# Earlier first LayerNorm for the next group, exchanged roles of two PSUM banks, and fewer split-precision experts

A Trainium2 kernel in raw Bass, reviewed for correctness before it was run.

## The reference

~~~python
import numpy as np
import jax
import jax.numpy as jnp
def _softmax(x, axis=-1):
    return jax.nn.softmax(x, axis=axis)
def _gelu(x):
    return jax.nn.gelu(x, approximate=True)
def _silu(x):
    return jax.nn.silu(x)
def _sigmoid(x):
    return jax.nn.sigmoid(x)
def _layernorm(x, axis=-1, eps=1e-05):
    m = jnp.mean(x, axis=axis, keepdims=True)
    v = jnp.var(x, axis=axis, keepdims=True)
    return (x - m) / jnp.sqrt(v + eps)
def _scatter_add(tgt, idx, src, axis=0):
    return tgt.at[idx].add(src)
def _segment_sum(src, seg, n):
    return jax.ops.segment_sum(src, seg, n)
kernel_name = 'mk_adaln_d1_jaxref_r8_52db2d'
def setup_inputs(seed: int=0):
    np.random.seed(seed)
    _w = jnp.asarray
    def _L0_attn_setup():
        import jax, jax.numpy as jnp
        import numpy as np
        B, S, HID, NH = (4, 512, 128, 16)
        D = HID // NH
        EPS = 1e-05
        def _delta_scan(q, k, v, beta):
            vsum = v.sum(-1)
            qs = jnp.moveaxis(q, 1, 0)
            ks_ = jnp.moveaxis(k, 1, 0)
            vs = jnp.moveaxis(vsum, 1, 0)
            bs = jnp.moveaxis(beta, 1, 0)
            def step(h, inp):
                q_t, k_t, vsum_t, beta_t = inp
                h = h * beta_t[..., None, None]
                h = h + (k_t * vsum_t[..., None])[:, :, None, :]
                o_t = jnp.einsum('bhj,bhjk->bhk', q_t, h)
                return (h, o_t)
            h0 = jnp.zeros((q.shape[0], q.shape[2], D, D), dtype=q.dtype)
            _, o = jax.lax.scan(step, h0, (qs, ks_, vs, bs))
            return jnp.moveaxis(o, 0, 1)
        key = jax.random.key(seed)
        ks = jax.random.split(key, 8)
        x = jax.random.normal(ks[0], (B, S, HID), dtype=jnp.float32)
        sc = 0.03
        Wq = jax.random.normal(ks[1], (HID, HID), dtype=jnp.float32) * sc
        Wk = jax.random.normal(ks[2], (HID, HID), dtype=jnp.float32) * sc
        Wv = jax.random.normal(ks[3], (HID, HID), dtype=jnp.float32) * sc
        Wbeta = jax.random.normal(ks[4], (HID, NH), dtype=jnp.float32) * sc
        b_beta = jnp.full((NH,), 0.9, dtype=jnp.float32)
        Wo = jax.random.normal(ks[5], (HID, HID), dtype=jnp.float32) * sc
        b_o = jnp.zeros((HID,), dtype=jnp.float32)
        ln_g = jnp.ones((HID,), dtype=jnp.float32)
        ln_b = jnp.zeros((HID,), dtype=jnp.float32)
        return {'x': x, 'Wq': Wq, 'Wk': Wk, 'Wv': Wv, 'Wbeta': Wbeta, 'b_beta': b_beta, 'Wo': Wo, 'b_o': b_o, 'ln_g': ln_g, 'ln_b': ln_b}
    _L0_attn_in = _L0_attn_setup()
    def _L0_ffn_setup():
        import jax, jax.numpy as jnp
        import numpy as np
        E = 8
        K = 2
        C = 128
        F = 256
        EPS = 1e-05
        key = jax.random.key(seed)
        ks = jax.random.split(key, 6)
        x = jax.random.normal(ks[0], (2, 128, C), dtype=jnp.float32)
        ln_gamma = 1.0 + 0.02 * jax.random.normal(ks[1], (C,), dtype=jnp.float32)
        ln_beta = 0.02 * jax.random.normal(ks[2], (C,), dtype=jnp.float32)
        gate_w = jax.random.normal(ks[3], (E, C), dtype=jnp.float32) / np.sqrt(C)
        w1 = jax.random.normal(ks[4], (E, F, C), dtype=jnp.float32) / np.sqrt(C)
        w2 = jax.random.normal(ks[5], (E, C, F), dtype=jnp.float32) / np.sqrt(F)
        return {'x': x, 'ln_gamma': ln_gamma, 'ln_beta': ln_beta, 'gate_w': gate_w, 'w1': w1, 'w2': w2}
    _L0_ffn_in = _L0_ffn_setup()
    _L0_c = _w((lambda *s: np.random.randn(*s).astype(np.float32) * 0.05)(8, 128))
    _L0_wmod = _w((lambda *s: np.random.randn(*s).astype(np.float32) * 0.05)(128, 6 * 128) * 128 ** (-0.5))
    _d = {'L0_attn_x': _L0_attn_in['x'], 'L0_attn_Wq': _L0_attn_in['Wq'], 'L0_attn_Wk': _L0_attn_in['Wk'], 'L0_attn_Wv': _L0_attn_in['Wv'], 'L0_attn_Wbeta': _L0_attn_in['Wbeta'], 'L0_attn_b_beta': _L0_attn_in['b_beta'], 'L0_attn_Wo': _L0_attn_in['Wo'], 'L0_attn_b_o': _L0_attn_in['b_o'], 'L0_attn_ln_g': _L0_attn_in['ln_g'], 'L0_attn_ln_b': _L0_attn_in['ln_b'], 'L0_ffn_ln_gamma': _L0_ffn_in['ln_gamma'], 'L0_ffn_ln_beta': _L0_ffn_in['ln_beta'], 'L0_ffn_gate_w': _L0_ffn_in['gate_w'], 'L0_ffn_w1': _L0_ffn_in['w1'], 'L0_ffn_w2': _L0_ffn_in['w2'], 'L0_c': _L0_c, 'L0_wmod': _L0_wmod}
    _x0 = _d['L0_attn_x']
    _d['L0_attn_x'] = jax.random.normal(jax.random.fold_in(jax.random.key(seed), 1), (8, 1024, 128), dtype=_x0.dtype)
    del _x0
    return _d
def reference(L0_attn_x, L0_attn_Wq, L0_attn_Wk, L0_attn_Wv, L0_attn_Wbeta, L0_attn_b_beta, L0_attn_Wo, L0_attn_b_o, L0_attn_ln_g, L0_attn_ln_b, L0_ffn_ln_gamma, L0_ffn_ln_beta, L0_ffn_gate_w, L0_ffn_w1, L0_ffn_w2, L0_c, L0_wmod):
    def _L0_attn_ref(x, Wq, Wk, Wv, Wbeta, b_beta, Wo, b_o, ln_g, ln_b):
        import jax, jax.numpy as jnp
        import numpy as np
        B, S, HID, NH = (4, 512, 128, 16)
        D = HID // NH
        EPS = 1e-05
        def _delta_scan(q, k, v, beta):
            vsum = v.sum(-1)
            qs = jnp.moveaxis(q, 1, 0)
            ks_ = jnp.moveaxis(k, 1, 0)
            vs = jnp.moveaxis(vsum, 1, 0)
            bs = jnp.moveaxis(beta, 1, 0)
            def step(h, inp):
                q_t, k_t, vsum_t, beta_t = inp
                h = h * beta_t[..., None, None]
                h = h + (k_t * vsum_t[..., None])[:, :, None, :]
                o_t = jnp.einsum('bhj,bhjk->bhk', q_t, h)
                return (h, o_t)
            h0 = jnp.zeros((q.shape[0], q.shape[2], D, D), dtype=q.dtype)
            _, o = jax.lax.scan(step, h0, (qs, ks_, vs, bs))
            return jnp.moveaxis(o, 0, 1)
        b, s, hid = x.shape
        residual = x
        q = (x @ Wq).reshape(b, s, NH, D)
        k = (x @ Wk).reshape(b, s, NH, D)
        v = (x @ Wv).reshape(b, s, NH, D)
        beta = jax.nn.sigmoid(x @ Wbeta + b_beta)
        o = _delta_scan(q, k, v, beta).reshape(b, s, hid)
        out = o @ Wo + b_o
        y = residual + out
        mu = y.mean(-1, keepdims=True)
        var = ((y - mu) ** 2).mean(-1, keepdims=True)
        return ln_g * (y - mu) * jax.lax.rsqrt(var + EPS) + ln_b
    def _L0_ffn_ref(x, ln_gamma, ln_beta, gate_w, w1, w2):
        import jax, jax.numpy as jnp
        import numpy as np
        E = 8
        K = 2
        C = 128
        F = 256
        EPS = 1e-05
        B, T, Cc = x.shape
        xf = x.reshape(-1, Cc)
        mu = jnp.mean(xf, axis=-1, keepdims=True)
        var = jnp.var(xf, axis=-1, keepdims=True)
        rn = (xf - mu) * jax.lax.rsqrt(var + EPS) * ln_gamma + ln_beta
        logits = rn @ gate_w.T
        probs = jax.nn.softmax(logits, axis=-1)
        rw, sel = jax.lax.top_k(probs, K)
        comb = jnp.sum(jax.nn.one_hot(sel, E, dtype=xf.dtype) * rw[..., None], axis=1)
        h = jax.nn.gelu(jnp.einsum('nc,efc->enf', xf, w1), approximate=False)
        y = jnp.einsum('enf,ecf->enc', h, w2)
        out = jnp.einsum('enc,ne->nc', y, comb)
        return out.reshape(B, T, Cc)
    x = L0_attn_x
    mod = (_silu(L0_c) @ L0_wmod).reshape(L0_c.shape[0], 6, 1, -1)
    sa, ca, ga, sb, cb, gb = (mod[:, 0], mod[:, 1], mod[:, 2], mod[:, 3], mod[:, 4], mod[:, 5])
    ga = (2 * (ga >= 0) - 1) * jnp.maximum(jnp.abs(ga), 0.25)
    gb = (2 * (gb >= 0) - 1) * jnp.maximum(jnp.abs(gb), 0.25)
    h = _layernorm(x, axis=-1) * (1 + ca) + sa
    x = x + ga * _L0_attn_ref(h, L0_attn_Wq, L0_attn_Wk, L0_attn_Wv, L0_attn_Wbeta, L0_attn_b_beta, L0_attn_Wo, L0_attn_b_o, L0_attn_ln_g, L0_attn_ln_b)
    h = _layernorm(x, axis=-1) * (1 + cb) + sb
    x = x + gb * _L0_ffn_ref(h, L0_ffn_ln_gamma, L0_ffn_ln_beta, L0_ffn_gate_w, L0_ffn_w1, L0_ffn_w2)
    return x
_drawn_inputs = setup_inputs
def setup_inputs(seed=0):
    import zlib
    import numpy as np
    out = dict(_drawn_inputs(seed))
    spreads = {'L0_attn_b_beta': (0.8999999761581421, 0.6),
     'L0_attn_b_o': (0.0, 0.296),
     'L0_attn_ln_g': (1.0, 0.2),
     'L0_attn_ln_b': (0.0, 0.296)}
    factors = {'L0_attn_Wbeta': 24.495, 'L0_ffn_ln_gamma': 200.0, 'L0_ffn_ln_beta': 198.925}
    for name, (base, spread) in spreads.items():
        noise = np.random.default_rng([zlib.crc32(name.encode()), seed]).standard_normal(out[name].shape)
        drawn = base * np.exp(spread * noise) if base else spread * noise
        out[name] = jnp.asarray(drawn.astype(out[name].dtype))
    for name, factor in factors.items():
        out[name] = (out[name] * factor).astype(out[name].dtype)
    return out
~~~

## The kernel before

This version passed the check below.

Parts that the change does not touch are left out, as marked.

~~~python
from contextlib import ExitStack
import concourse.bass as bass
from concourse import mybir
F32 = mybir.dt.float32
F32R = mybir.dt.float32r
U32 = mybir.dt.uint32
ALU = mybir.AluOpType
ACT = mybir.ActivationFunctionType
AX_X = mybir.AxisListType.X
P = 128
TILES = 4
TOK = TILES * P
EPS = 1e-5
GATE_FLOOR = 0.25
EXP_SQUARINGS = 2
SPLIT = (0, 1, 3, 5)
class Group:
    def __init__(self, b, k):
        self.b, self.k = b, k
    def __add__(self, n):
        return Group(self.b, self.k + n)
    def __sub__(self, n):
        return Group(self.b, self.k - n)
    @property
    def slot(self):
        return self.k % 2
    @property
    def number(self):
        return 2 * self.b + self.k
    @property
    def batch(self):
        return self.b + self.k // 2
def exists(group):
    return not isinstance(group.b, int) or group.number >= 0
def nth(group, per, n):
    return (2 * per) * group.b + (per * group.k + n)
def turn(group, by=16):
    return by * group.b + by * (group.k // 2 + 1)
def adaln_moe_kernel(nc, x, cT, wmod, wq, wk, wv, wbeta, b_beta, wo, vectors, gateT,
                     w1T, w2T, out):
    GROUPS = x.shape[0]
    BATCHES = cT.shape[1]
    HEADS = wbeta.shape[1]
    D = P // HEADS
    E = gateT.shape[1]
    assert GROUPS == 2 * BATCHES and E == 8
    with ExitStack() as ctx:
        def sb(name, shape, dt=F32):
            return ctx.enter_context(nc.sbuf_tensor(name, shape, dt))
        def psum(name, shape):
            return ctx.enter_context(nc.psum_tensor(name, shape, F32))
        def sem(name):
            return ctx.enter_context(nc.semaphore(name))
        up_ps = psum("up_ps", [P, 3, TOK])
        down_ps = psum("down_ps", [P, 2, TOK])
        ps0 = psum("ps0", [P, TOK])
        ps1 = psum("ps1", [P, TOK])
        ps2 = psum("ps2", [P, TOK])
        W2_SPLIT = max(SPLIT) + 1
        ident = sb("ident", [P, P])
        minus_half = sb("minus_half", [P, TILES])
# ... lines 62 to 73 left out
        Q, K, V, BETA, OUT = range(5)
# ... lines 75 to 95 left out
        row_cols = sb("row_cols", [P, BATCHES, 4])
        scale_h = sb("scale_h", [P, BATCHES])
        rows = sb("rows", [P, BATCHES, 4, P])
        SCALE_A, SHIFT_A, SCALE_B, SHIFT_B = range(4)
# ... lines 100 to 105 left out
        ln1_nmr = sb("ln1_nmr", [P, TILES])
        n1_tm = sb("n1_tm", [P, TOK])
        h_cm = sb("h_cm", [P, TOK])
        h_hi = sb("h_hi", [P, TOK], F32R)
        h_lo = sb("h_lo", [P, TOK], F32R)
        beta_tanh = sb("beta_tanh", [P, TOK])
        beta_cm = sb("beta_cm", [P, TOK])
        vsum_cm = sb("vsum_cm", [P, TOK])
        kv_cm = sb("kv_cm", [P, TOK])
        state_cm = sb("state_cm", [P, 2, TOK])
        o_cm = sb("o_cm", [P, TOK])
        o_hi = sb("o_hi", [P, TOK], F32R)
        o_lo = sb("o_lo", [P, TOK], F32R)
        z_cm = sb("z_cm", [P, TOK])
        xb_tm = sb("xb_tm", [P, 2, TOK])
        lnz_bn = sb("lnz_bn", [P, TILES, 6])
        lnz_mv = sb("lnz_mv", [P, TILES, 2])
        lnz_ve = sb("lnz_ve", [P, TILES])
        lnz_r = sb("lnz_r", [P, TILES])
        lnz_neg = sb("lnz_neg", [P, TILES])
        lnz_nmr = sb("lnz_nmr", [P, TILES])
        nz_tm = sb("nz_tm", [P, TOK])
        nza_tm = sb("nza_tm", [P, TOK])
        x2_tm = sb("x2_tm", [P, 4 * TOK])
# ... lines 130 to 202 left out
        n1_done = sem("n1_done")
        n1_turned = sem("n1_turned")
        h_done = sem("h_done")
        h_hi_done = sem("h_hi_done")
        h_lo_done = sem("h_lo_done")
        beta_ps_done = sem("beta_ps_done")
        v_ps_done = sem("v_ps_done")
        k_ps_done = sem("k_ps_done")
        q_ps_done = sem("q_ps_done")
        beta_tanh_done = sem("beta_tanh_done")
        vsum_done = sem("vsum_done")
        beta_done = sem("beta_done")
        kv_done = sem("kv_done")
        scan_done = sem("scan_done")
        o_done = sem("o_done")
# ... lines 218 to 221 left out
        xb_done = sem("xb_done")
        z_turned = sem("z_turned")
        lnz_bn_done = sem("lnz_bn_done")
        lnz_mv_done = sem("lnz_mv_done")
        lnz_ve_done = sem("lnz_ve_done")
        lnz_r_done = sem("lnz_r_done")
        lnz_neg_done = sem("lnz_neg_done")
        lnz_nmr_done = sem("lnz_nmr_done")
        nz_done = sem("nz_done")
        nza_done = sem("nza_done")
        x2_done = sem("x2_done")
# ... lines 233 to 277 left out
        gated_turned = sem("gated_turned")
        out_done = sem("out_done")
        block = ctx.enter_context(nc.Block())
        def run(engine, slot):
# ... lines 282 to 296 left out
        def tile(t):
            return slice(t * P, (t + 1) * P)
        def tiles_of(rows):
            return lambda t: rows[:, tile(t)]
        CHUNKS = 2 * E
        UP_BANK = [0, 1, 2] * 5 + [1]
        def chunk_before(c):
            for back in range(1, CHUNKS):
                if UP_BANK[(c - back) % CHUNKS] == UP_BANK[c]:
                    return (c - back) % CHUNKS, int(c < back)
        split_before = [sum(e < n for e in SPLIT) for n in range(E + 1)]
        NS = len(SPLIT)
        def first_of_all(g):
            return isinstance(g.b, int) and g.number == 0
        def has_next(g):
            return not (isinstance(g.b, int) and g.number + 1 >= GROUPS)
        def row_of(which, g, tiles=None):
            batch = g.batch
# ... lines 315 to 319 left out
            return rows[:, at, which, :].broadcast_to([P, TILES, P])
        def batch_col(cols_of_batches, g):
            batch = g.batch
            return cols_of_batches[:, batch:batch + 1] if isinstance(batch, int) \
# ... lines 324 to 333 left out
        def gb_of(g):
            return batch_col(gates[:, 1, :], g)
        @block.sync
        def _(sp):
# ... lines 338 to 355 left out
            def slot(s, experts, late, early):
                if s == 1 and early and has_next(early) and not first_of_all(early):
                    load_x(early + 1)
                if s == 0 and experts:
# ... lines 360 to 367 left out
            def store(g):
                sp.wait_ge(out_done, nth(g, 1, 1))
                settle(sp)
                sp.dma_start(out[g.number], out_tm[:, g.slot, :]).then_inc(stored[g.slot], 16)
# ... lines 372 to 376 left out
        def _(pool):
# ... lines 378 to 395 left out
            def shift(g, mv, neg, neg_done, r, r_done, nmr, nmr_done):
# ... lines 397 to 400 left out
                nc.gpsimd.tensor_tensor(nmr[:], neg[:], r[:], ALU.mult).then_inc(nmr_done, 1)
            def ln1_scales(g):
                rstd(g, ln1_mv, ln1_mv_done, ln1_ve, ln1_ve_done, ln1_r, ln1_r_done, n1_done)
                shift(g, ln1_mv, ln1_neg, ln1_neg_done, ln1_r, ln1_r_done, ln1_nmr, ln1_nmr_done)
# ... lines 405 to 420 left out
            def slot(s, experts, late, early):
                if experts and s == 0 and exists(experts - 1):
                    add_expert(experts - 1, E - 1)
                if late:
                    if s == 0:
                        rstd(late, lnz_mv, lnz_mv_done, lnz_ve, lnz_ve_done, lnz_r, lnz_r_done, nz_done)
                        shift(late, lnz_mv, lnz_neg, lnz_neg_done, lnz_r, lnz_r_done, lnz_nmr, lnz_nmr_done)
                    if s == 2:
                        rstd(late, ln2_mv, ln2_mv_done, ln2_ve, ln2_ve_done, ln2_r, ln2_r_done, n2_done)
                        shift(late, ln2_mv, ln2_neg, ln2_neg_done, ln2_r, ln2_r_done, ln2_nmr, ln2_nmr_done)
                if early and s == 1:
                    pool.wait_ge(h_hi_done, nth(early, 1, 1))
                    if exists(early - 1):
                        pool.wait_ge(q_ps_done, nth(early - 1, 1, 1))
                    nc.gpsimd.tensor_tensor(h_lo[:], h_cm[:], h_hi[:].bitcast(F32), ALU.subtract)\
                        .then_inc(h_lo_done, 1)
                if experts:
                    if s == 0:
                        spread(experts, 0)
                    elif s == 1:
                        spread(experts, 1)
                        spread(experts, 2)
                    elif s < 7:
                        spread(experts, s + 1)
                    if s >= 2:
                        add_expert(experts, s - 1)
                if late and s == 4:
                    rstd(late, ln3_mv, ln3_mv_done, ln3_ve, ln3_ve_done, ln3_r, ln3_r_done, logits_scaled)
                if early:
                    if s == (7 if first_of_all(early) else 5):
                        if first_of_all(early):
                            pool.wait_ge(rows_done, 1)
                        elif first_of_all(early - 2):
                            pool.wait_ge(rows_done, BATCHES)
                        if exists(early - 2):
                            pool.wait_ge(x2_done, nth(early - 2, 1, 1))
                        settle(pool)
                        nc.gpsimd.tensor_tensor(by_tile(xb_tm[:, early.slot, :]), by_tile(x_tm[:, early.slot, :]),
                                                row_of(SHIFT_A, early, TILES), ALU.add).then_inc(xb_done, 1)
                    if s == 5 and first_of_all(early):
                        pool.wait_ge(w2_hi_done, 1)
                        nc.gpsimd.tensor_tensor(w2_lo[:], w2[:, 0:W2_SPLIT], w2_hi[:].bitcast(F32), ALU.subtract)\
                            .then_inc(w2_split, 1)
                    if s == 6 and has_next(early):
                        ln1_scales(early + 1)
            ln1_scales(Group(0, 0))
            run(pool, slot)
            add_expert(Group(BATCHES - 1, 1), E - 1)
        @block.scalar
        def _(act):
            act.dma_start(cols[:, 1:6], vectors).then_inc(s_weights["cols"], 16)
            act.dma_start(cols[:, 0:1], b_beta.rearrange("(h o) -> h o", o=1).broadcast_to([HEADS, D]))\
                .then_inc(s_weights["cols"], 16)
            act.dma_start(gate[:], gateT).then_inc(s_weights["gate"], 16)
            act.wait_ge(consts, 5)
            nc.scalar.activation(table_warm[:], minus_half[:], ACT.Gelu)
            act.wait_ge(s_weights["c"], 16)
            nc.scalar.activation(c_tanh[:], c_sb[:], ACT.Tanh, scale=0.5).then_inc(silu_tanh_done, 1)
            def first_norm(g):
                act.wait_ge(ln1_nmr_done, nth(g, 1, 1))
                if exists(g - 1):
                    act.wait_ge(n1_turned, nth(g - 1, 1, 1))
                normalize(n1_tm, tiles_of(x_tm[:, g.slot, :]), ln1_r, ln1_nmr, n1_done)
            def normalize(dst, src, r, nmr, done):
                for t in range(TILES):
                    ins = nc.scalar.activation(dst[:, tile(t)], src(t), ACT.Identity, scale=r[:, t:t + 1],
                                               bias=nmr[:, t:t + 1])
                ins.then_inc(done, 1)
            def gelu(g, e):
                for f in range(2):
                    c = 2 * e + f
                    act.wait_ge(up_done, nth(g, CHUNKS, c + 1))
                    if f == 0:
                        if e >= 2:
                            act.wait_ge(down_done, nth(g, E, e - 1))
                        elif exists(g - 1):
                            act.wait_ge(down_done, nth(g - 1, E, e + 7))
                    if e in SPLIT:
                        nc.scalar.activation(gelu_hi[:, e % 2, f, :], up_ps[:, UP_BANK[c], :], ACT.Gelu)\
                            .then_inc(gelu_hi_done, 1)
                    nc.scalar.activation(gelu_cm[:, e % 2, f, :], up_ps[:, UP_BANK[c], :], ACT.Gelu)\
                        .then_inc(gelu_done, 1)
            def gate_sum(g):
# ... lines 504 to 506 left out
                settle(act)
                nc.scalar.activation(gated_cm[:], sum_cm[:, g.slot, :], ACT.Copy, scale=gb_of(g))\
                    .then_inc(gated_done, 1)
            def copy_rows(b):
                act.wait_ge(rows_ps_done, b + 1)
                nc.scalar.activation(rows[:, b].rearrange("p w c -> p (w c)"), row_bank(b), ACT.Copy)\
                    .then_inc(rows_done, 1)
            def slot(s, experts, late, early):
                if late and first_of_all(late) and s < BATCHES - 1:
                    copy_rows(s + 1)
                if s == 7 and late:
                    act.wait_ge(root_done, nth(late, 1, 1))
                    for n in range(EXP_SQUARINGS):
                        if n:
                            act.wait_ge(squared, nth(late, EXP_SQUARINGS, n))
                        elif exists(late - 1):
                            act.wait_ge(exp_sum_done, nth(late - 1, 1, 1))
                        nc.scalar.activation(powers[:, n + 1], powers[:, n], ACT.Square).then_inc(squared, 1)
                if experts and s == 0:
                    act.wait_ge(comb_turned, nth(experts, 1, 1))
                    if exists(experts - 1):
                        act.wait_ge(row_loaded, nth(experts - 1, 16, 16))
                    nc.scalar.activation(comb_em[:], ps2[0:E * TILES, 0:P], ACT.Copy).then_inc(comb_em_done, 1)
                if experts and s < 7:
                    gelu(experts, s + 1)
                if s == 7 and late:
                    gelu(late, 0)
                if late and s == 1:
                    act.wait_ge(lnz_nmr_done, nth(late, 1, 1))
                    if exists(late - 1):
                        act.wait_ge(nza_done, nth(late - 1, 1, 1))
                    normalize(nz_tm, tiles_of(ps0), lnz_r, lnz_nmr, nz_done)
                if late and s == 3:
                    act.wait_ge(ln2_nmr_done, nth(late, 1, 1))
                    if exists(late - 1):
                        act.wait_ge(n2c_done, nth(late - 1, 1, 1))
                    settle(act)
                    normalize(n2_tm, lambda t: x2_of(late, t * P, P), ln2_r, ln2_nmr, n2_done)
                if early and s == 7 and has_next(early):
                    first_norm(early + 1)
                if s == 5 and experts and exists(experts - 1):
                    gate_sum(experts - 1)
                if early:
                    if s == 0:
                        act.wait_ge(n1_turned, nth(early, 1, 1))
                        if first_of_all(early):
                            act.wait_ge(mod_cols_done, 1)
                        if exists(early - 1):
                            act.wait_ge(z_done, nth(early - 1, 1, 1))
                        settle(act)
                        nc.scalar.activation(h_cm[:], ps1[:], ACT.Identity, scale=batch_col(scale_h[:], early),
                                             bias=batch_col(mods[:, 0, :], early)).then_inc(h_done, 1)
                        act.wait_ge(h_done, nth(early, 1, 1))
                        if exists(early - 1):
                            act.wait_ge(q_ps_done, nth(early - 1, 1, 1))
                        nc.scalar.activation(h_hi[:], h_cm[:], ACT.Copy).then_inc(h_hi_done, 1)
                        if first_of_all(early):
                            act.wait_ge(s_weights["w1"], 16)
                            nc.scalar.activation(w1_hi[:], w1[:], ACT.Copy).then_inc(w1_hi_done, 1)
                    if s == 2:
                        act.wait_ge(beta_ps_done, nth(early, 1, 1))
                        if first_of_all(early):
                            act.wait_ge(half_b_beta_done, 1)
                        if exists(early - 1):
                            act.wait_ge(beta_done, nth(early - 1, 1, 1))
                        nc.scalar.activation(beta_tanh[:], ps1[:], ACT.Tanh, scale=0.5, bias=half_b_beta[:])\
                            .then_inc(beta_tanh_done, 1)
                        act.wait_ge(beta_tanh_done, nth(early, 1, 1))
                        if exists(early - 1):
                            act.wait_ge(scan_done, nth(early - 1, 1, 1))
                        nc.scalar.activation(beta_cm[:], beta_tanh[:], ACT.Identity, scale=0.5, bias=half[:])\
                            .then_inc(beta_done, 1)
                        act.wait_ge(v_ps_done, nth(early, 1, 1))
                        if exists(early - 1):
                            act.wait_ge(kv_done, nth(early - 1, 1, 1))
                        nc.scalar.activation(vsum_cm[:], ps0[:], ACT.Copy).then_inc(vsum_done, 1)
                        if first_of_all(early):
                            act.wait_ge(s_weights["w2"], 16)
                            nc.scalar.activation(w2_hi[:], w2[:, 0:W2_SPLIT], ACT.Copy).then_inc(w2_hi_done, 1)
                    if s == 5:
                        act.wait_ge(o_done, nth(early, 1, 1))
                        if exists(early - 1):
                            act.wait_ge(out_ps_done, nth(early - 1, 1, 1))
                        nc.scalar.activation(o_hi[:], o_cm[:], ACT.Copy).then_inc(o_hi_done, 1)
                        if first_of_all(early):
                            copy_rows(0)
                if late:
                    if s == 4:
                        act.wait_ge(h2_turned, nth(late, 1, 1))
                        if exists(late - 2):
                            act.wait_ge(up_done, nth(late - 2, CHUNKS, CHUNKS))
                        nc.scalar.activation(h2_hi[:, late.slot, :], ps2[:], ACT.Copy).then_inc(h2_hi_done, 1)
                    if s == 6:
                        act.wait_ge(below_done, nth(late, 1, 1))
                        if exists(late - 1):
                            act.wait_ge(root_done, nth(late - 1, 1, 1))
                        nc.scalar.activation(exp_tanh[:], below[:], ACT.Tanh, scale=0.5 / 2 ** EXP_SQUARINGS)\
                            .then_inc(exp_tanh_done, 1)
            first_norm(Group(0, 0))
# ... lines 606 to 608 left out
        def _(dve):
            done = [0]
            def then(ins):
                done[0] += 1
                ins.then_inc(setup_step, 1)
                dve.wait_ge(setup_step, done[0])
            def first_stats(g):
                dve.wait_ge(x_loaded[g.slot], turn(g))
                stats(g, tiles_of(x_tm[:, g.slot, :]), ln1_bn, ln1_bn_done, ln1_mv, ln1_mv_done, ln1_nmr_done)
            def stats(g, src, bn, bn_done, mv, mv_done, mv_used):
                settle(dve)
                for t in range(TILES):
# ... lines 621 to 628 left out
                ins.then_inc(mv_done, 1)
            first_stats(Group(0, 0))
            dve.wait_ge(silu_tanh_done, 1)
            then(nc.vector.tensor_scalar(c_sig[:], c_tanh[:], 0.5, 0.5, ALU.mult, ALU.add))
# ... lines 633 to 639 left out
            dve.wait_ge(s_weights["wbeta"], 16)
            nc.vector.tensor_copy(by_head(attn_w[:, BETA, :]), repeated(wbeta_sb[:]))
            dve.wait_ge(s_weights["wv"], 16)
            nc.vector.tensor_reduce(head_sums[:, 0, :], by_head(wv_sb[:]), AX_X, ALU.add)
            dve.wait_ge(mods_ps_done, 1)
            nc.vector.tensor_copy(mods[:, 0, :], ps0[:, 0:BATCHES])
            nc.vector.tensor_scalar(scale_h[:], ps0[:, BATCHES:2 * BATCHES], 1.0, None, ALU.add)\
                .then_inc(mod_cols_done, 1)
            dve.wait_ge(s_weights["wq"], 16)
# ... lines 649 to 693 left out
            def add_residual(g):
                dve.wait_ge(gated_turned, nth(g, 1, 1))
                if exists(g - 2):
                    dve.wait_ge(stored[g.slot], turn(g - 2))
                nc.vector.tensor_tensor(out_tm[:, g.slot, :], ps0[:], x2_of(g), ALU.add)\
                    .then_inc(out_done, 1)
            def early_work(s, early):
                if s == 4:
                    dve.wait_ge(k_ps_done, nth(early, 1, 1))
                    dve.wait_ge(vsum_done, nth(early, 1, 1))
                    nc.vector.tensor_tensor(kv_cm[:], ps1[:], vsum_cm[:], ALU.mult).then_inc(kv_done, 1)
                    dve.wait_ge(beta_done, nth(early, 1, 1))
                    dve.wait_ge(kv_done, nth(early, 1, 1))
                    if exists(early - 2):
                        dve.wait_ge(o_done, nth(early - 2, 1, 1))
# ... lines 709 to 713 left out
                    if exists(early - 1):
                        dve.wait_ge(o_lo_done, nth(early - 1, 1, 1))
                    nc.vector.tensor_tensor(o_cm[:], ps0[:], state_cm[:, early.slot, :], ALU.mult)\
                        .then_inc(o_done, 1)
                if s == 5:
                    dve.wait_ge(o_hi_done, nth(early, 1, 1))
                    nc.vector.tensor_tensor(o_lo[:], o_cm[:], o_hi[:].bitcast(F32), ALU.subtract)\
                        .then_inc(o_lo_done, 1)
                if s == 2 and first_of_all(early):
                    dve.wait_ge(w1_hi_done, 1)
                    nc.vector.tensor_tensor(w1_lo[:], w1[:], w1_hi[:].bitcast(F32), ALU.subtract)\
                        .then_inc(w1_split, 1)
                if s == 7:
                    dve.wait_ge(out_ps_done, nth(early, 1, 1))
                    if exists(early - 1):
                        dve.wait_ge(z_turned, nth(early - 1, 1, 1))
                    nc.vector.scalar_tensor_tensor(out=z_cm[:], in0=ps1[:], scalar=cols[:, 1:2], in1=h_cm[:],
                                                   op0=ALU.add, op1=ALU.add).then_inc(z_done, 1)
                if s == 7 and first_of_all(early):
                    dve.wait_ge(gate_ps_done, 1)
                    then(nc.vector.tensor_tensor(gate_mid[:], gate_gamma[:], ps2[:, 0:E], ALU.subtract))
                    nc.vector.tensor_copy(gate_bias[:], ps2[:, E:2 * E])
                    then(nc.vector.tensor_copy(gate_split_w[:, 0, :], gate_mid[:]))
                    nc.vector.tensor_tensor(gate_split_w[:, 1, :], gate_mid[:], gate_split_w[:, 0, :].bitcast(F32),
                                            ALU.subtract).then_inc(gate_split, 1)
            def late_work(s, late):
                if s == 0:
                    dve.wait_ge(z_turned, nth(late, 1, 1))
                    stats(late, tiles_of(ps0), lnz_bn, lnz_bn_done, lnz_mv, lnz_mv_done, lnz_nmr_done)
                if s == 1:
                    dve.wait_ge(nz_done, nth(late, 1, 1))
                    if not exists(late - 1):
                        dve.wait_ge(rows_done, 1)
                    elif first_of_all(late - 1):
                        dve.wait_ge(rows_done, BATCHES)
                    nc.vector.tensor_tensor(by_tile(nza_tm[:]), by_tile(nz_tm[:]), row_of(SCALE_A, late, TILES),
                                            ALU.mult).then_inc(nza_done, 1)
                    dve.wait_ge(nza_done, nth(late, 1, 1))
                    dve.wait_ge(xb_done, nth(late, 1, 1))
                    nc.vector.tensor_tensor(x2_of(late), nza_tm[:], xb_tm[:, late.slot, :], ALU.add)\
                        .then_inc(x2_done, 1)
                if s == 2:
                    dve.wait_ge(x2_done, nth(late, 1, 1))
                    stats(late, lambda t: x2_of(late, t * P, P), ln2_bn, ln2_bn_done, ln2_mv, ln2_mv_done, ln2_nmr_done)
                if s == 3:
                    dve.wait_ge(n2_done, nth(late, 1, 1))
                    nc.vector.tensor_tensor(by_tile(n2c_tm[:]), by_tile(n2_tm[:]), row_of(SCALE_B, late, TILES),
                                            ALU.mult).then_inc(n2c_done, 1)
                    dve.wait_ge(n2c_done, nth(late, 1, 1))
# ... lines 763 to 766 left out
                    dve.wait_ge(h2_done, nth(late, 1, 1))
                    stats(late, tiles_of(h2_tm), ln3_bn, ln3_bn_done, ln3_mv, ln3_mv_done, ln3_ve_done)
                if s == 6:
                    dve.wait_ge(logits_ps_done, nth(late, 1, 1))
# ... lines 771 to 815 left out
                        .then_inc(exp_chosen_done, 1)
                    dve.wait_ge(exp_sum_done, nth(late, 1, 1))
                    nc.vector.reciprocal(exp_sum_rec[:], exp_sum[:]).then_inc(exp_sum_rec_done, 1)
                    dve.wait_ge(exp_sum_rec_done, nth(late, 1, 1))
                    dve.wait_ge(exp_chosen_done, nth(late, 1, 1))
                    if exists(late - 1):
                        dve.wait_ge(comb_turned, nth(late - 1, 1, 1))
                    nc.vector.tensor_tensor(comb_tm[:].rearrange("p e t -> p t e"), exp_chosen[:],
                                            exp_sum_rec[:].rearrange("p (t o) -> p t o", o=1)
                                            .broadcast_to([P, TILES, E]), ALU.mult).then_inc(comb_done, 1)
            def slot(s, experts, late, early):
                if s == (4 if late and first_of_all(late) else 5) and late:
                    dve.wait_ge(h2_hi_done, nth(late, 1, 1))
                    nc.vector.tensor_tensor(h2_lo[:, late.slot, :], ps2[:], h2_hi[:, late.slot, :].bitcast(F32),
                                            ALU.subtract).then_inc(h2_lo_done, 1)
                if experts:
                    if s:
                        scale_expert(experts, s - 1)
                    elif exists(experts - 1):
                        scale_expert(experts - 1, E - 1)
                if early and s == 6 and has_next(early) and not first_of_all(early - 1):
                    first_stats(early + 1)
                if late:
                    late_work(s, late)
                if s == 7 and experts and exists(experts - 1):
                    add_residual(experts - 1)
                if early and s == 6 and first_of_all(early - 1):
                    first_stats(early + 1)
                if early:
                    early_work(s, early)
                if experts and s < 7 and s + 1 in SPLIT:
                    gelu_low(experts, s + 1)
                if late and s == 7 and 0 in SPLIT:
                    gelu_low(late, 0)
            run(dve, slot)
            scale_expert(Group(BATCHES - 1, 1), E - 1)
            add_residual(Group(BATCHES - 1, 1))
        @block.tensor
        def _(pe):
            pe.wait_ge(s_weights["wmod"], 16)
            pe.wait_ge(silu_done, 1)
            for n in range(6):
                ins = nc.tensor.matmul((ps0 if n < 2 else ps2)[:, n * BATCHES:(n + 1) * BATCHES], wmod_sb[:, n * P:(n + 1) * P], silu_c[:],
                                       start=True, stop=True)
                if n in (1, 5):
                    ins.then_inc(mods_ps_done, 1)
            def product(dst, w_hi, w_lo, x_hi, x_lo):
                nc.tensor.matmul(dst, w_hi, x_hi, start=True, stop=False)
                nc.tensor.matmul(dst, w_lo, x_hi, start=False, stop=False)
                return nc.tensor.matmul(dst, w_hi, x_lo, start=False, stop=True)
            def turn_tiles(dst, src):
                for t in range(TILES):
                    ins = nc.tensor.transpose(dst[:, tile(t)], src[:, tile(t)], ident[:])
                return ins
            def project(dst, which, x_hi, x_lo):
                return product(dst, attn_hi[:, which, :], attn_lo[:, which, :], x_hi[:], x_lo[:])
            def up(g, e):
# ... lines 873 to 883 left out
            def down(g, e):
# ... lines 885 to 888 left out
                dst = down_ps[:, e % 2, :]
                if e in SPLIT:
                    for f in range(2):
                        pe.wait_ge(gelu_hi_done, nth(g, 2 * NS, 2 * split_before[e] + f + 1))
# ... lines 893 to 903 left out
            def turn_gated(g):
                pe.wait_ge(gated_done, nth(g, 1, 1))
                turn_tiles(ps0, gated_cm).then_inc(gated_turned, 1)
            def make_rows(b):
                if b == 0:
# ... lines 909 to 916 left out
            def slot(s, experts, late, early):
                if late and first_of_all(late) and s < BATCHES - 1:
                    make_rows(s + 1)
                if experts and s < 7:
                    up(experts, s + 1)
                if s == 0 and experts:
                    pe.wait_ge(comb_done, nth(experts, 1, 1))
                    nc.tensor.transpose(ps2[0:E * TILES, 0:P], comb_tm[:].rearrange("p e t -> p (e t)"), ident[:])\
                        .then_inc(comb_turned, 1)
                if s == 6 and late:
                    if not exists(late - 1):
                        pe.wait_ge(gate_split, 1)
                    pe.wait_ge(h2_lo_done, nth(late, 1, 1))
                    for t in range(TILES):
                        both = ps2[:, 2 * t * E:2 * (t + 1) * E]
                        nc.tensor.matmul(both, h2_hi[:, late.slot, tile(t)],
                                         gate_split_w[:].rearrange("p w e -> p (w e)"), start=True, stop=False)
                        ins = nc.tensor.matmul(both[:, 0:E], h2_lo[:, late.slot, tile(t)], gate_split_w[:, 0, :],
                                               start=False, stop=True)
                    ins.then_inc(logits_ps_done, 1)
                if s == 7 and late:
                    if not exists(late - 1):
                        pe.wait_ge(w1_split, 1)
                    up(late, 0)
                if s == 0 and late:
                    pe.wait_ge(z_done, nth(late, 1, 1))
                    turn_tiles(ps0, z_cm).then_inc(z_turned, 1)
                if s == 0 and early:
                    pe.wait_ge(n1_done, nth(early, 1, 1))
                    if not exists(early - 1):
                        pe.wait_ge(consts, 5)
                    turn_tiles(ps1, n1_tm).then_inc(n1_turned, 1)
                if s == 6:
                    if experts and exists(experts - 1):
                        if early:
                            pe.wait_ge(o_done, nth(early, 1, 1))
                        turn_gated(experts - 1)
                    if early:
                        pe.wait_ge(o_hi_done, nth(early, 1, 1))
                        pe.wait_ge(o_lo_done, nth(early, 1, 1))
                        pe.wait_ge(kv_done, nth(early, 1, 1))
                        project(ps1[:], OUT, o_hi, o_lo).then_inc(out_ps_done, 1)
                if experts:
                    if s == 0 and not exists(experts - 1):
                        pe.wait_ge(w2_split, 1)
                        pe.wait_ge(rows_done, BATCHES)
                    down(experts, s)
                if s == 4 and late:
                    pe.wait_ge(h2_done, nth(late, 1, 1))
                    if exists(late - 1):
                        pe.wait_ge(comb_em_done, nth(late - 1, 1, 1))
                    else:
                        pe.wait_ge(gate_split, 1)
                    turn_tiles(ps2, h2_tm).then_inc(h2_turned, 1)
                if s == 2 and early:
                    if not exists(early - 1):
                        pe.wait_ge(attn_split, 1)
                    pe.wait_ge(h_hi_done, nth(early, 1, 1))
                    pe.wait_ge(h_lo_done, nth(early, 1, 1))
                    project(ps1[:], BETA, h_hi, h_lo).then_inc(beta_ps_done, 1)
                    if late:
                        pe.wait_ge(nz_done, nth(late, 1, 1))
                    project(ps0[:], V, h_hi, h_lo).then_inc(v_ps_done, 1)
                if s == 3 and early:
                    pe.wait_ge(beta_tanh_done, nth(early, 1, 1))
                    project(ps1[:], K, h_hi, h_lo).then_inc(k_ps_done, 1)
                    pe.wait_ge(vsum_done, nth(early, 1, 1))
                    project(ps0[:], Q, h_hi, h_lo).then_inc(q_ps_done, 1)
                    if first_of_all(early):
                        make_rows(0)
                        pe.wait_ge(gate_gamma_done, 1)
                        nc.tensor.matmul(ps2[:, 0:E], mean_w[:], gate_gamma[:], start=True, stop=True)
                        nc.tensor.matmul(ps2[:, E:2 * E], cols[:, 3:4].broadcast_to([P, P]), gate[:],
                                         start=True, stop=True).then_inc(gate_ps_done, 1)
            run(pe, slot)
            turn_gated(Group(BATCHES - 1, 1))
def kernel(**inputs):
    import numpy as np
    import concourse.bacc as bacc
    from concourse import mybir as mb
    from concourse.bass_utils import run_bass_kernel_spmd
    def a(name):
        return np.asarray(inputs["L0_" + name])
    x = a("attn_x")
    B, S, C = x.shape
    groups = B * S // TOK
    E, F, _ = a("ffn_w1").shape
# ... lines 1004 to 1016 left out
    args = [nc.dram_tensor("in_" + n, v.shape, mb.dt.from_np(v.dtype), kind="ExternalInput").ap()
            for n, v in arrays.items()]
    out = nc.dram_tensor("out", (groups, P, TOK), mb.dt.float32, kind="ExternalOutput").ap()
# ... lines 1020 to 1024 left out
~~~

## The change

The change starts the next group's first LayerNorm sooner: statistics move to slot 3, scales to slot 4 and normalisation to slot 6, so the transposes at the top of the next step find their input ready. The PSUM banks `ps0` and `ps1` trade roles for the `z` and `n1` transposes, which lets the V projection start before the late group has finished normalising out of the other bank. The residual add moves behind the early work on VectorE, with an explicit `out_done` wait protecting its bank. `SPLIT` shrinks to two experts to save activation and subtraction work.

~~~diff
--- before.py
+++ after.py
@@ -12,9 +12,9 @@
 TOK = TILES * P
 EPS = 1e-5
 GATE_FLOOR = 0.25
 EXP_SQUARINGS = 2
-SPLIT = (0, 1, 3, 5)
+SPLIT = (0, 1)
 class Group:
     def __init__(self, b, k):
         self.b, self.k = b, k
     def __add__(self, n):
@@ -446,8 +446,10 @@
                         add_expert(experts, s - 1)
                 if late and s == 4:
                     rstd(late, ln3_mv, ln3_mv_done, ln3_ve, ln3_ve_done, ln3_r, ln3_r_done, logits_scaled)
                 if early:
+                    if s == 4 and has_next(early):
+                        ln1_scales(early + 1)
                     if s == (7 if first_of_all(early) else 5):
                         if first_of_all(early):
                             pool.wait_ge(rows_done, 1)
                         elif first_of_all(early - 2):
@@ -460,10 +462,8 @@
                     if s == 5 and first_of_all(early):
                         pool.wait_ge(w2_hi_done, 1)
                         nc.gpsimd.tensor_tensor(w2_lo[:], w2[:, 0:W2_SPLIT], w2_hi[:].bitcast(F32), ALU.subtract)\
                             .then_inc(w2_split, 1)
-                    if s == 6 and has_next(early):
-                        ln1_scales(early + 1)
             ln1_scales(Group(0, 0))
             run(pool, slot)
             add_expert(Group(BATCHES - 1, 1), E - 1)
         @block.scalar
@@ -534,16 +534,16 @@
                 if late and s == 1:
                     act.wait_ge(lnz_nmr_done, nth(late, 1, 1))
                     if exists(late - 1):
                         act.wait_ge(nza_done, nth(late - 1, 1, 1))
-                    normalize(nz_tm, tiles_of(ps0), lnz_r, lnz_nmr, nz_done)
+                    normalize(nz_tm, tiles_of(ps1), lnz_r, lnz_nmr, nz_done)
                 if late and s == 3:
                     act.wait_ge(ln2_nmr_done, nth(late, 1, 1))
                     if exists(late - 1):
                         act.wait_ge(n2c_done, nth(late - 1, 1, 1))
                     settle(act)
                     normalize(n2_tm, lambda t: x2_of(late, t * P, P), ln2_r, ln2_nmr, n2_done)
-                if early and s == 7 and has_next(early):
+                if early and s == 6 and has_next(early):
                     first_norm(early + 1)
                 if s == 5 and experts and exists(experts - 1):
                     gate_sum(experts - 1)
                 if early:
@@ -553,9 +553,9 @@
                             act.wait_ge(mod_cols_done, 1)
                         if exists(early - 1):
                             act.wait_ge(z_done, nth(early - 1, 1, 1))
                         settle(act)
-                        nc.scalar.activation(h_cm[:], ps1[:], ACT.Identity, scale=batch_col(scale_h[:], early),
+                        nc.scalar.activation(h_cm[:], ps0[:], ACT.Identity, scale=batch_col(scale_h[:], early),
                                              bias=batch_col(mods[:, 0, :], early)).then_inc(h_done, 1)
                         act.wait_ge(h_done, nth(early, 1, 1))
                         if exists(early - 1):
                             act.wait_ge(q_ps_done, nth(early - 1, 1, 1))
@@ -563,8 +563,12 @@
                         if first_of_all(early):
                             act.wait_ge(s_weights["w1"], 16)
                             nc.scalar.activation(w1_hi[:], w1[:], ACT.Copy).then_inc(w1_hi_done, 1)
                     if s == 2:
+                        act.wait_ge(v_ps_done, nth(early, 1, 1))
+                        if exists(early - 1):
+                            act.wait_ge(kv_done, nth(early - 1, 1, 1))
+                        nc.scalar.activation(vsum_cm[:], ps0[:], ACT.Copy).then_inc(vsum_done, 1)
                         act.wait_ge(beta_ps_done, nth(early, 1, 1))
                         if first_of_all(early):
                             act.wait_ge(half_b_beta_done, 1)
                         if exists(early - 1):
@@ -575,12 +579,8 @@
                         if exists(early - 1):
                             act.wait_ge(scan_done, nth(early - 1, 1, 1))
                         nc.scalar.activation(beta_cm[:], beta_tanh[:], ACT.Identity, scale=0.5, bias=half[:])\
                             .then_inc(beta_done, 1)
-                        act.wait_ge(v_ps_done, nth(early, 1, 1))
-                        if exists(early - 1):
-                            act.wait_ge(kv_done, nth(early - 1, 1, 1))
-                        nc.scalar.activation(vsum_cm[:], ps0[:], ACT.Copy).then_inc(vsum_done, 1)
                         if first_of_all(early):
                             act.wait_ge(s_weights["w2"], 16)
                             nc.scalar.activation(w2_hi[:], w2[:, 0:W2_SPLIT], ACT.Copy).then_inc(w2_hi_done, 1)
                     if s == 5:
@@ -738,9 +738,9 @@
                                             ALU.subtract).then_inc(gate_split, 1)
             def late_work(s, late):
                 if s == 0:
                     dve.wait_ge(z_turned, nth(late, 1, 1))
-                    stats(late, tiles_of(ps0), lnz_bn, lnz_bn_done, lnz_mv, lnz_mv_done, lnz_nmr_done)
+                    stats(late, tiles_of(ps1), lnz_bn, lnz_bn_done, lnz_mv, lnz_mv_done, lnz_nmr_done)
                 if s == 1:
                     dve.wait_ge(nz_done, nth(late, 1, 1))
                     if not exists(late - 1):
                         dve.wait_ge(rows_done, 1)
@@ -832,18 +832,16 @@
                     if s:
                         scale_expert(experts, s - 1)
                     elif exists(experts - 1):
                         scale_expert(experts - 1, E - 1)
-                if early and s == 6 and has_next(early) and not first_of_all(early - 1):
+                if early and s == 3 and has_next(early):
                     first_stats(early + 1)
                 if late:
                     late_work(s, late)
+                if early:
+                    early_work(s, early)
                 if s == 7 and experts and exists(experts - 1):
                     add_residual(experts - 1)
-                if early and s == 6 and first_of_all(early - 1):
-                    first_stats(early + 1)
-                if early:
-                    early_work(s, early)
                 if experts and s < 7 and s + 1 in SPLIT:
                     gelu_low(experts, s + 1)
                 if late and s == 7 and 0 in SPLIT:
                     gelu_low(late, 0)
@@ -939,14 +937,16 @@
                         pe.wait_ge(w1_split, 1)
                     up(late, 0)
                 if s == 0 and late:
                     pe.wait_ge(z_done, nth(late, 1, 1))
-                    turn_tiles(ps0, z_cm).then_inc(z_turned, 1)
+                    turn_tiles(ps1, z_cm).then_inc(z_turned, 1)
                 if s == 0 and early:
                     pe.wait_ge(n1_done, nth(early, 1, 1))
                     if not exists(early - 1):
                         pe.wait_ge(consts, 5)
-                    turn_tiles(ps1, n1_tm).then_inc(n1_turned, 1)
+                    if experts and exists(experts - 2):
+                        pe.wait_ge(out_done, nth(experts - 2, 1, 1))
+                    turn_tiles(ps0, n1_tm).then_inc(n1_turned, 1)
                 if s == 6:
                     if experts and exists(experts - 1):
                         if early:
                             pe.wait_ge(o_done, nth(early, 1, 1))
@@ -972,12 +972,12 @@
                     if not exists(early - 1):
                         pe.wait_ge(attn_split, 1)
                     pe.wait_ge(h_hi_done, nth(early, 1, 1))
                     pe.wait_ge(h_lo_done, nth(early, 1, 1))
-                    project(ps1[:], BETA, h_hi, h_lo).then_inc(beta_ps_done, 1)
+                    project(ps0[:], V, h_hi, h_lo).then_inc(v_ps_done, 1)
                     if late:
                         pe.wait_ge(nz_done, nth(late, 1, 1))
-                    project(ps0[:], V, h_hi, h_lo).then_inc(v_ps_done, 1)
+                    project(ps1[:], BETA, h_hi, h_lo).then_inc(beta_ps_done, 1)
                 if s == 3 and early:
                     pe.wait_ge(beta_tanh_done, nth(early, 1, 1))
                     project(ps1[:], K, h_hi, h_lo).then_inc(k_ps_done, 1)
                     pe.wait_ge(vsum_done, nth(early, 1, 1))
~~~

## The check

The check is the build for the chip, then a run in the instruction-level simulator with its race detector on. The run must end, and the outputs must be finite and agree with the reference within bounds. The ways it can end:

A. it passes
B. a data race: two accesses to the same memory (SBUF, PSUM or DRAM) that nothing orders, a PSUM bank conflict among them
C. a semaphore race: a wait that different increments can meet, or an increment or clear that is not ordered with a wait and can change what the wait sees
D. deadlock or hang: instructions wait on each other for ever, whether the build finds the cycle, the simulator stops, or the run times out
E. NaN or inf turns up in an output or on the way
F. wrong values: finite, but they differ from the reference by more than the check allows
G. a read of memory that was never written or still holds another tile's data, or an access out of bounds
H. the build refuses the kernel: no space, an operand or instruction that the hardware rules do not allow, or a check of the builder such as low-precision accumulation
I. the chip stops the program with an error

## The review, before the run

The notation is step g: early = g, late = g-1, experts = g-2.

**`ps1`, steady state.**
- The `z` transposes follow `pe.wait_ge(z_done, nth(late, 1, 1))`, so the OUT result has been read.
- VectorE `stats` and ScalarE `normalize(nz_tm, tiles_of(ps1), ...)` read it next. BETA waits for `nz_done`, which covers both readers through `lnz_mv`, Pool and `lnz_nmr`.
- K waits for `beta_tanh_done` and OUT waits for `kv_done`. Safe.

**`ps0`, steady state.**
- At slot 6 of step g-1, `turn_gated` writes group g-4, and `add_residual` reads it in slot 7. `z_done` no longer covers that read, because `early_work` now runs first.
- The new `pe.wait_ge(out_done, nth(experts - 2, 1, 1))` names group g-4 and needs the value g-3. That is the right count.
- At g = 1 to 3 no gated transpose came before. The last reader is `o_cm`, covered by the `o_hi_done`/`o_lo_done` waits at slot 6.
- V waits for `h_hi_done`, which follows the `h_cm` read. Q waits for `vsum_done`, and `turn_gated` waits for `o_done`.
- In the tail steps no early group exists. There `gated_done` depends on the last `scale_expert`, which VectorE issues after the previous `add_residual`. Safe.

**`ps0`, step 0: the least trusted place.**
- The PE prologue is unchanged: `(ps0 if n < 2 else ps2)[:, n * BATCHES:(n + 1) * BATCHES]`. The first two modulation products sit in columns 0 to 15 of `ps0`, with BATCHES = 8.
- VectorE reads them with `nc.vector.tensor_copy(mods[:, 0, :], ps0[:, 0:BATCHES])` and the `scale_h` instruction, which raises `mod_cols_done`.
- Group 0's `turn_tiles(ps0, n1_tm)` now overwrites all 512 columns of that bank. In the old version it wrote `ps1`, which the prologue never used.
- PE waits for `n1_done` and `consts` >= 5 before those transposes. The `out_done` wait is skipped because `experts` does not exist.
- `n1_done` comes from ScalarE `first_norm`, after Pool's `ln1_nmr_done`, after VectorE's `first_stats(Group(0, 0))`. VectorE issues `first_stats` before the modulation copies.
- `consts` cannot supply the order. ScalarE waits for it before `silu_tanh_done`, which VectorE needs before it reaches the copies.
- `silu_done` also precedes the copies, since it gates the products themselves.
- The `mod_cols_done` wait shown guards ScalarE's `h_cm`, after `n1_turned`. It does not hold PE back.
- So PE's write and VectorE's two reads of one bank are unordered. The old first reuse of `ps0` was V, behind `attn_split` and `h_hi_done`, and ScalarE raises `h_hi_done` only after its `mod_cols_done` wait.
- Timing may well favour the reads, since normalisation takes several more instructions on Pool and ScalarE. That is not an order. The Trainium skill's PSUM page says that TensorE writing a bank and quadrant while VectorE reads it is a collision, even at different columns.

**Earlier LayerNorm.**
- `first_stats(early + 1)` at slot 3 waits for `x_loaded`. SyncE issues that load at slot 1; group 1's load is presumably in the hidden prologue.
- In step 1 the load of group 2 should depend on group 0's `xb_done`, from Pool at slot 7 of step 0. No cycle.
- Pool slot 4 follows VectorE slot 3, and ScalarE slot 6 follows Pool. `n1_tm` is reused only after `n1_turned`, and the scale buffers are guarded by `n1_done`.

**ScalarE slot 2.** The vsum-then-beta order matches PE's V-then-BETA order. `nz_done` was raised at slot 1. No deadlock.

**Counts.** `NS` and `split_before` derive from `SPLIT`, so the `gelu_hi_done` thresholds scale with it. `W2_SPLIT` becomes 2, which covers experts 0 and 1.

**Numerics.** Experts 3 and 5 lose their `gelu_hi` and `gelu_lo` products. What that does to the margin the shown lines do not settle, but that matters only at the final comparison.

Chances: A 7%, B 80%, C 2%, D 3%, E 1%, F 5%, G 1%, H 1%, I 0%.

Forecast: B

## The result

The version failed with a data race.

~~~text
PsumBankConflict: PSUM bank conflict (core 0): PE WRITE(ps0) and the earlier DVE READ(ps0) both use PSUM bank 5, partitions 0-31, and nothing orders them: the earlier instruction is DVE instruction #15 and engine PE is only synchronized with DVE instructions through #10. Two engines may not access one 2048-byte PSUM bank within the same 32-partition quadrant at the same time, reads included and whether or not their bytes overlap (here partitions 0-127 on DVE and 0-127 on PE): the bank is one single-ported RAM per partition and the hardware does not arbitrate. On trn2 the NEFF runs to completion and NRT reports TRAINIUM_NC_ERROR_TYPE_PSUM_COLLISION (NRT_EXEC_COMPLETED_WITH_ERR, code 1004), a colliding read can return corrupted data and a colliding Activation or DVE write is mostly dropped; measured for every pairing of a PE write, an Activation read or write and a DVE read or write in one block, clean across quadrants and across banks. Order the two with a semaphore wait, or put them on different banks. (neuron-cc's scheduler fences such pairs, in a pass concourse does not run; Tile serializes the accesses to each PSUM bank.)
Prior Instruction I-2065 : DVE TensorScalarPtr out=[dt.float32@scale_h_set:[[8, 128], [1, 8]]] in=[dt.float32@ps0_set+8:[[512, 128], [1, 8]], 1] op0=AluOpType.add reverse0=False op1=AluOpType.bypass reverse1=False apply_transpose=False is_tensor_scalar_addr=False is_scalar_tensor_tensor=False is_tensor_tensor_scan=False negate_second_output=False  update:S[mod_cols_done]++1
Current Instruction I-3611 :  PE Matmult wait:S[consts]>=5 out=[dt.float32@ps0_set:[[512, 128], [1, 128]]] in=[dt.float32@ident_set:[[128, 128], [1, 128]], dt.float32@n1_tm_set:[[512, 128], [1, 128]]] start_tensor_calc=True stop_tensor_calc=True is_transpose=True tile_size=(128, 128) tile_position=(0, 0) 
~~~

## The repair

A later version passed the same check. Against the failing version:

~~~diff
--- before.py
+++ after.py
@@ -937,18 +937,19 @@
                         pe.wait_ge(w1_split, 1)
                     up(late, 0)
                 if s == 0 and late:
                     pe.wait_ge(z_done, nth(late, 1, 1))
                     turn_tiles(ps1, z_cm).then_inc(z_turned, 1)
                 if s == 0 and early:
                     pe.wait_ge(n1_done, nth(early, 1, 1))
                     if not exists(early - 1):
                         pe.wait_ge(consts, 5)
+                        pe.wait_ge(mod_cols_done, 1)
                     if experts and exists(experts - 2):
                         pe.wait_ge(out_done, nth(experts - 2, 1, 1))
                     turn_tiles(ps0, n1_tm).then_inc(n1_turned, 1)
                 if s == 6:
                     if experts and exists(experts - 1):
                         if early:
                             pe.wait_ge(o_done, nth(early, 1, 1))
                         turn_gated(experts - 1)
                     if early:
~~~

## Why

**The fault.** Before the change, group 0's `n1` tiles were transposed into `ps1`. The change writes `turn_tiles(ps0, n1_tm).then_inc(n1_turned, 1)` instead, so they go into a bank that the PE prologue has already used.

The prologue puts two of the six modulation products into `ps0`, through `(ps0 if n < 2 else ps2)[:, n * BATCHES:(n + 1) * BATCHES]`. VectorE reads them with two instructions:

- `nc.vector.tensor_copy(mods[:, 0, :], ps0[:, 0:BATCHES])`
- `nc.vector.tensor_scalar(scale_h[:], ps0[:, BATCHES:2 * BATCHES], ...)`, which raises `mod_cols_done`.

The tool names the second as the prior instruction. It reads `ps0_set+8`, eight elements wide, and its update is `S[mod_cols_done]++1`. The current instruction is a PE transpose with `wait:S[consts]>=5`, which reads the first 128 columns of `n1_tm` and writes the start of `ps0`. That wait stands under `if not exists(early - 1)`, so this is group 0's first tile.

**Why nothing orders them.** Each wait that PE passes before the transposes leads back to something earlier than the two reads:

- The `wmod` load and `silu_done` gate the products themselves.
- `n1_done` leads back through ScalarE and Pool to `first_stats(Group(0, 0))`, which VectorE issues before the reads.
- `consts` is awaited by ScalarE before `silu_tanh_done`, and VectorE needs that one before it gets to the reads.
- The new `out_done` wait is skipped, because no `experts` group exists in the first step.

The message agrees: PE is synchronised with VectorE through #10, and the read is #15. Which instruction #10 is cannot be counted, since lines of that part are left out.

ScalarE does wait for `mod_cols_done`, but the wait shown stands before `h_cm` and after `n1_turned`. That is downstream of the PE write and cannot hold it back. In the old code the first later PE write of `ps0` was the V projection. It waits for `h_hi_done`, which ScalarE raises after its `mod_cols_done` wait, so the order came indirectly. Exchanging the banks put a PE write ahead of that chain.

**The repair.** It adds one line, `pe.wait_ge(mod_cols_done, 1)`, in group 0's branch just before the transposes. The semaphore is raised by the second of the two reads, and VectorE's queue is in order, so the `mods` copy comes before it. PE can now write `ps0` only once the modulation columns are out.

This is a cure and does not merely silence the check: it adds the missing order between the reads and the write. It closes no cycle in the shown code. Among the shown waits, `mod_cols_done` needs the PE products, which PE has already issued, and the loads and `silu_tanh_done` awaited before the reads. The later version ran to its end.

**What has nothing to do with it.** The repair changes no other line. The shorter `SPLIT`, the earlier first LayerNorm, the move of `add_residual`, the `out_done` wait, the V-before-BETA order and the `z` transposes in `ps1` all remain in the version that passed. That run clears them under this check.

**Not settled.** The message shows one pair. The first read, into `mods`, lacks the order by the same argument, but no message names it. What values the failing version would have produced is also not shown, since the check stopped at the race.

## On a chip

It could do harm: the Trainium skill's PSUM page says that a TensorE write and a VectorE read of one bank and quadrant at the same time raise a collision error and mostly corrupt the read. The code also allows a worse order, since VectorE waits for the `wbeta` and `wv` loads before these reads; with a late load, the transposes could overwrite the modulation columns before they are read. Whether the accesses would meet on a chip was not run.

## The review in hindsight

The review was right in letter, place and cause. The step that decided it was to treat step 0 apart from the steady state and ask who had last used `ps0` before the exchanged transposes. It found the prologue's modulation products and VectorE's two reads. It then closed each possible source of order in turn: `n1_done`, `consts`, `silu_done` and the skipped `out_done`.

It also kept apart a wait that exists from a wait that helps: "The `mod_cols_done` wait shown guards ScalarE's `h_cm`, after `n1_turned`. It does not hold PE back." The repair puts that very semaphore on PE. Its account of why the old code was safe, through `h_hi_done`, holds in the shown lines.

One small weakness remains. The remark "Timing may well favour the reads" passed over the `wbeta` and `wv` waits that VectorE meets before them, which can delay the reads by the length of a load. It drew no conclusion from that remark.

## What to carry to other kernels

When a change moves a job from one PSUM bank to another, list every earlier user of the new bank, the one-time setup included, and for each of them find the wait that orders its last access before the first new write. Check the first trip by itself: waits written for the steady state are often skipped there, as `out_done` was here. A wait on the right semaphore in another engine helps only if it comes before something that the writing engine waits for ahead of its write.
